# A change to a kernel

A Trainium2 kernel in raw Bass. Each change is traced through the code before it is run; then its result is given, and at the end why.

## The inputs

From the reference program:

~~~python
kernel_name = 'mk_xattn_ffn_d4_seqx_r8_e91ff7'
~~~

The reference program's inputs, by name, type and shape:

~~~text
x: float32 [128, 64, 128]
ctx_1024: float32 [128, 64, 128]
mask_Bx1xSxS2_if1: int32 [128, 1, 64, 64]
mask_Bx1x1xS2_bk0: bool [128, 1, 1, 64]
mask_Bx1xSxS2_ik1: int32 [128, 1, 64, 64]
mask_BxSxS2_ik1: int32 [128, 64, 64]
L0_xattn_W_q: float32 [128, 128]
L0_xattn_b_q: float32 [128]
L0_xattn_W_k: float32 [128, 128]
L0_xattn_b_k: float32 [128]
L0_xattn_W_v: float32 [128, 128]
L0_xattn_b_v: float32 [128]
L0_xattn_W_o: float32 [128, 128]
L0_xattn_b_o: float32 [128]
L0_ffn_gate_w: float32 [128, 8]
L0_ffn_gate_b: float32 [8]
L0_ffn_expert_w: float32 [8, 128, 128]
L0_ffn_expert_b: float32 [8, 128]
L1_xattn_Wq: float32 [128, 128]
L1_xattn_Wk: float32 [128, 128]
L1_xattn_Wv: float32 [128, 128]
L1_xattn_Wo: float32 [128, 128]
L1_xattn_rel_bias: float32 [16, 32]
L1_ffn_gate_w: float32 [2, 128]
L1_ffn_w1: float32 [2, 128, 512]
L1_ffn_b1: float32 [2, 512]
L1_ffn_w2: float32 [2, 512, 128]
L1_ffn_b2: float32 [2, 128]
L1_ffn_sw1: float32 [128, 512]
L1_ffn_sb1: float32 [512]
L1_ffn_sw2: float32 [512, 128]
L1_ffn_sb2: float32 [128]
L2_xattn_Wq: float32 [128, 128]
L2_xattn_bq: float32 [128]
L2_xattn_Wk: float32 [128, 128]
L2_xattn_bk: float32 [128]
L2_xattn_Wv: float32 [128, 128]
L2_xattn_bv: float32 [128]
L2_xattn_Wo: float32 [128, 128]
L2_xattn_bo: float32 [128]
L2_ffn_router_w: float32 [7, 128]
L2_ffn_routing_bias: float32 [7]
L2_ffn_sw1: float32 [352, 128]
L2_ffn_sw2: float32 [128, 352]
L2_ffn_sw3: float32 [352, 128]
L2_ffn_ew1: float32 [7, 352, 128]
L2_ffn_ew2: float32 [7, 128, 352]
L2_ffn_ew3: float32 [7, 352, 128]
L3_xattn_gamma: float32 [128]
L3_xattn_beta: float32 [128]
L3_ffn_Wq: float32 [4, 128, 128]
L3_ffn_bq: float32 [4, 128]
L3_ffn_Wk: float32 [4, 128, 128]
L3_ffn_bk: float32 [4, 128]
L3_ffn_Wv: float32 [4, 128, 128]
L3_ffn_bv: float32 [4, 128]
L3_ffn_Wg1: float32 [128, 128]
L3_ffn_bg1: float32 [128]
L3_ffn_Wg2: float32 [128, 4]
L3_ffn_bg2: float32 [4]
L3_ffn_Wo: float32 [128, 128]
L3_ffn_bo: float32 [128]
~~~

## The kernel

This version passes the check below. Parts that the changes do not touch are left out, as marked.

~~~python
from contextlib import ExitStack
import itertools
import math
import numpy as np
import concourse.bass as bass
from concourse import mybir
ALU = mybir.AluOpType
ACT = mybir.ActivationFunctionType
AX = mybir.AxisListType
F32 = mybir.dt.float32
F32R = mybir.dt.float32r
BF16 = mybir.dt.bfloat16
I32 = mybir.dt.int32
U8 = mybir.dt.uint8
P = 128
S = 64
B2 = 2
H = 16
DH = P // H
RING = 4
# ... lines 21 to 24 left out
def wait(eng, sem, n, last=None):
    if isinstance(n, int):
        if last is not None:
            n = min(n, last)
        if n <= 0:
            return
    eng.wait_ge(sem, n)
# ... lines 32 to 44 left out
def allocate(c, nc, ctx, NT):
    c.nc, c.NT = nc, NT
# ... lines 47 to 52 left out
    c.ident = c.sb("ident", [P, P])
# ... lines 54 to 56 left out
def load_x(c, x_dram, parts, sems, rel=None, first=None):
    NT = c.NT
# ... lines 59 to 61 left out
    with ExitStack() as ctx:
# ... lines 63 to 91 left out
        def _(pool):
            run = chain(pool, made)
            run(pool.memset(c.ident[:, :], 0.0))
            run(pool.affine_select(out=c.ident[:, :], in_=c.ident[:, :], compare_op=ALU.not_equal, fill=1.0,
                                   base=0, pattern=[[-1, P]], channel_multiplier=1))
            run(pool.tensor_copy(c.ident_bf[:, :], c.ident[:, :]))
# ... lines 98 to 137 left out
def spread_relative(sp, rel, spread):
    for b in range(B2):
        sp.dma_start(rel["bias"][S * b:S * b + S, :, :],
                     bass.AP(rel["scratch"].tensor, 0, [[1, S], [2 * S, H], [1, S]])).then_inc(spread, 16)
def split_relative(pool, rel, spread, made):
    bias, high, parts = rel["bias"], rel["high"], rel["parts"]
    pool.wait_ge(spread, 16 * B2)
    pool.tensor_copy(parts[0:S, :, :], bias[0:S, :, :]).then_inc(made, 1)
    pool.tensor_copy(high[S:P, :, :], bias[S:P, :, :]).then_inc(made, 1)
    pool.wait_ge(made, 2)
    pool.tensor_tensor(parts[S:P, :, :], bias[S:P, :, :], high[S:P, :, :], ALU.subtract).then_inc(made, 1)
    pool.wait_ge(made, 3)
class Scales:
# ... lines 151 to 186 left out
    def scalar(self, act):
        c = self.c
        if self.times is not None:
            dst, src, factor = self.times
            act.activation(dst, src, ACT.Copy, scale=factor).then_inc(self.times_made, 1)
# ... lines 192 to 203 left out
        def _(dve):
            scales.vector(dve)
            dve.wait_ge(scales.made, 1)
        @block.scalar
        def _(act):
            scales.scalar(act)
def attention(c, name, sems, w, mask=None, key_mask=False, rel=None, scale=1.0, ctxT=None, q_bias=None, k_bias=None,
# ... lines 211 to 217 stand in the diff
        pb = lambda n, shape: ctx.enter_context(nc.psum_tensor(f"{name}_{n}", shape, F32))
        sem = lambda n: sems(f"{name}_{n}")
        xhat = sb("xhat", [P, RING, P])
        xT = sb("xT", [P, RING, P])
        if moe:
            Wa, Wc = sb("weights_first", [P, RING, B2, 3 * P]), sb("weights_both", [P, RING, B2, 3 * P])
            wa_made, wc_made, stored = sem("wa_made"), sem("wc_made"), sem("stored")
            w_all = w["all"][:, :, :, :].rearrange("p e j n -> p (e j n)")
        ctx_sb = None if moe else sb("ctxT", [P, RING, P])
# ... lines 227 to 229 left out
        On = sb("On", [P, RING, P])
        oT = sb("oT", [P, RING, P])
        less = sb("less_max", [P, 2, H, S])
        PT = sb("probs_T", [P, 2, 8, P])
        Vb = sb("Vblk", [P, RING, B2, 8, 2, DH + 1])
        mx = sb("mx", [P, RING, H])
        rden = sb("rden", [P, RING, H])
        if masked:
            MC = 1 if key_mask else 4
            M_raw = sb("mask_raw", [P, RING, MC, S], U8 if key_mask else I32)
            Mb = sb("mask_bias", [P, RING, MC, S], BF16)
        psS = pb("S", [P, 4, 512])
        psPT = pb("PT", [P, 512])
# ... lines 243 to 249 stand in the diff
        qk_done, qk_kept, v_done, v_kept = sem("qk_done"), sem("qk_kept"), sem("v_done"), sem("v_kept")
        wide_made, mask_made, s_done = sem("wide_made"), sem("mask_made"), sem("s_done")
        max_made, less_made = sem("max_made"), sem("less_made")
        pt0_done, pt1_done, pt0_kept, pt1_kept = sem("pt0_done"), sem("pt1_done"), sem("pt0_kept"), sem("pt1_kept")
        o_done, rden_made, on_made = sem("o_done"), sem("rden_made"), sem("on_made")
        oT_done, oT_kept, y_done = sem("oT_done"), sem("oT_kept"), sem("y_done")
        mask_filled = sem("mask_filled") if key_mask else None
        x_based, x_summed, stats_made, zeroed = sem("x_based"), sem("x_summed"), sem("stats_made"), sem("zeroed")
# ... lines 258 to 272 left out
        def at(i, r, lag):
            u = i - lag
            if not isinstance(u, int) or 0 <= u < NT:
                yield u, (r - lag) % RING
# ... lines 277 to 280 left out
        def _(sp):
            def step(i, r):
# ... lines 283 to 291 left out
                for u, s in at(i, r, 0):
                    if not moe:
                        wait(sp, v_done, u - 3)
                        sp.dma_start(ctx_sb[:, s, :], ctxT[:, bass.ds(u * P, P)]).then_inc(ctx_loaded[s], 16)
# ... lines 296 to 307 left out
            if not moe:
                run_steps(sp, NT, DEPTH, RING, step)
# ... lines 310 to 317 left out
            else:
                for u in range(0, NT, GT):
                    sp.wait_ge(x_summed, u + GT)
# ... lines 321 to 324 left out
        def _(pool):
# ... lines 326 to 332 left out
            def step(i, r):
# ... lines 334 to 337 left out
                if moe:
                    for u, s in at(i, r, 1):
                        wait(pool, xhat_made, u + 1)
                for u, s in at(i, r, 3):
                    wait(pool, qk_kept, u + 1)
# ... lines 343 to 348 left out
                if not moe:
                    for u, s in at(i, r, 0):
                        wait(pool, xT_done, u - 3)
                        scales.ready(pool, u)
                        pool.tensor_scalar(xhat[:, s, :], c.x[:, u, :], c.rstd[:, bass.ds(u, 1)],
                                           c.nmr[:, bass.ds(u, 1)], ALU.mult, ALU.add).then_inc(xhat_made, 1)
# ... lines 355 to 373 left out
            run_steps(pool, NT, DEPTH, RING, step)
# ... lines 375 to 377 left out
        def _(pe):
            def transposed(u, s, half):
                for gj in range(4):
                    h = 8 * half + 2 * gj
                    mm = pe.transpose(psPT[:, P * gj:P * gj + P],
                                      less[:, s % 2, h:h + 2, :].rearrange("p h k -> p (h k)"), c.ident[:, :])
# ... lines 384 to 415 left out
            def weighted(u, s):
                for gj in range(8):
                    for q in (0, 2, 1, 3):
                        rows = slice(32 * q, 32 * q + 32)
                        mm = pe.matmul(psO[rows, 18 * gj:18 * gj + 18], PT[:, s % 2, gj, rows],
                                       Vb[:, s, q // 2, gj].rearrange("p h d -> p (h d)"),
                                       start=gj == 0, stop=True, skip_group_check=True,
                                       tile_position=(0, 32 * q))
                return mm
            def step(i, r):
                if isinstance(i, int) and 2 <= i < 6:
# ... lines 427 to 470 stand in the diff
                    transposed(u, s, 1).then_inc(pt1_done, 1)
            def moe_step(i, r):
                if isinstance(i, int) and 2 <= i < 6:
                    for _ in range(12):
                        pe.matmul(psO[:, 0:P], c.ident_bf[:, :], c.ident_bf[:, :], start=True, stop=True)
                for u, s in at(i, r, 4):
                    wait(pe, qk_kept, u + 2, NT)
                    wait(pe, v_kept, u)
                    for b in range(B2):
                        for h in range(2):
                            mm = pe.matmul(psQKV[S * h:S * h + S, 256 + S * b:256 + S * b + S].rearrange(
# ... lines 482 to 485 left out
                    mm.then_inc(v_done, 1)
                scores(i, r)
                for u, s in at(i, r, 1):
                    wait(pe, xhat_made, u + 1)
                    wait(pe, xT_kept, u)
                    wait(pe, x_summed, u - 6)
# ... lines 492 to 498 stand in the diff
                    transposed(u, s, 0).then_inc(pt0_done, 1)
                for u, s in at(i, r, 2):
                    wait(pe, xT_kept, u + 1)
                    wait(pe, qk_kept, u)
                    wait(pe, v_kept, u - 1)
                    wait(pe, wc_made, u + 1)
                    for o in (0, P):
                        for b in range(B2):
                            mm = pe.matmul(psQKV[:, o + S * b:o + S * b + S], Wc[:, s, b, o:o + P],
                                           xT[:, s, S * b:S * b + S], start=o == 0 and b == 0, stop=True,
                                           skip_group_check=True)
                    mm.then_inc(qk_done, 1)
                for u, s in at(i, r, 6):
                    wait(pe, oT_kept, u)
                    wait(pe, v_kept, u + 1)
                    wait(pe, pt1_kept, u + 1)
                    weighted(u, s).then_inc(o_done, 1)
                for u, s in at(i, r, 7):
# ... lines 517 to 523 stand in the diff
                    transposed(u, s, 1).then_inc(pt1_done, 1)
            run_steps(pe, NT, DEPTH, RING, moe_step if moe else step)
        @block.scalar
# ... lines 527 to 532 stand in the diff
                        _, first_at = nc.values_load_multi_w_load_instructions(
                            moe["at"][0:1, 0, bass.ds(B2 * u, B2)], engines=(mybir.EngineType.Activation,),
                            min_val=0, max_val=3 * 3 * P, skip_runtime_bounds_check_because=IN_RANGE)
                for u, s in at(i, r, 4):
                    if isinstance(u, int) and u == 0:
                        act.wait_ge(zeroed, 3)
                    wait(act, v_done, u + 1)
                    wait(act, o_done, u - 3)
                    for h in range(2):
                        if not moe:
# ... lines 543 to 583 stand in the diff
                    wait(act, wide_made, u - 3)
                    qd, kd = still, flat
                    if moe:
                        for b in range(B2):
                            cols = slice(S * b, S * b + S)
                            act.activation(qd[:, s, cols], psQKV[:, cols], ACT.Identity, scale=scale,
                                           bias=moe["q_bias"][:, bass.ds(B2 * u + b, 1)])
                            last = act.activation(kd[:, s, cols], psQKV[:, P + S * b:P + S * b + S], ACT.Identity,
                                                  bias=moe["k_bias"][:, bass.ds(B2 * u + b, 1)])
                        last.then_inc(qk_kept, 1)
                    elif q_bias is not None:
                        scales.ready(act, u, True)
                        act.activation(qd[:, s, :], psQKV[:, 0:P], ACT.Identity, scale=scale, bias=q_bias)
                        act.activation(kd[:, s, :], psQKV[:, P:2 * P], ACT.Identity, bias=k_bias).then_inc(qk_kept, 1)
                    else:
                        act.activation(qd[:, s, :], psQKV[:, 0:P], ACT.Copy)
                        act.activation(kd[:, s, :], psQKV[:, P:2 * P], ACT.Copy).then_inc(qk_kept, 1)
                if moe:
                    for u, s in at(i, r, 0):
                        act.activation(Wa[:, s, 1, :], w_all[:, bass.ds(first_at[1], 3 * P)], ACT.Copy,
                                       scale=moe["two"][:, 0, bass.ds(B2 * u + 1, 1)]).then_inc(wa_made, 1)
                for u, s in at(i, r, 5):
                    wait(act, pt1_done, u + 1)
                    act.activation(PT[:, s % 2, 4:8, :].rearrange("p g n -> p (g n)"), psPT[:, :], ACT.Exp
                                   ).then_inc(pt1_kept, 1)
                for u, s in at(i, r, 0) if moe else ():
                    wait(act, xT_done, u - 3)
                    act.activation(xhat[:, s, :], c.x[:, u, :], ACT.Identity, bias=c.nmr[:, bass.ds(u, 1)],
                                   scale=c.rstd[:, bass.ds(u, 1)]).then_inc(xhat_made, 1)
            run_steps(act, NT, DEPTH, RING, step)
        @block.vector
        def _(dve):
            if scales:
                scales.vector(dve)
            def step(i, r):
# ... lines 619 to 623 left out
                if moe:
                    for u, s in at(i, r, 1):
# ... lines 626 to 628 left out
                        wait(dve, xT_done, u + 1)
                        wait(dve, v_done, u - 3)
                        dve.tensor_copy(xT[:, s, :], psTY[:, 0:P]).then_inc(xT_kept, 1)
# ... lines 632 to 639 left out
                if moe:
                    for u, s in at(i, r, 1):
                        wait(dve, wa_made, u + 1)
                        for b in range(B2):
                            last = dve.scalar_tensor_tensor(
                                out=Wc[:, s, b, :], in0=w_all[:, bass.ds(second_at[b], 3 * P)],
                                scalar=moe["two"][:, 1, bass.ds(B2 * u + b, 1)], in1=Wa[:, s, b, :],
                                op0=ALU.mult, op1=ALU.add)
# ... lines 648 to 667 stand in the diff
                    for q in chunks_at.get(i, ()):
                        dve.wait_ge(c.landed[q], 16)
                        for t in range(q * CH, q * CH + CH):
                            dve.bn_stats(c.stats[:, t, :], c.x[:, t, :]).then_inc(rest_stats, 1)
                    if i == 8:
                        dve.wait_ge(rest_stats, NT - ready)
                        rest.moments(dve, 0, 0)
# ... lines 675 to 694 left out
            run_steps(dve, NT, DEPTH, RING, step)
            if not moe:
                dve.wait_ge(stats_made, NT)
def linear_attention(c, name, sems, w, mask, scale, ctxT, q_bias, k_bias, v_bias, out_bias, times):
    nc, NT = c.nc, c.NT
    DEPTH = 8
    FILL = 1e-9
    with ExitStack() as ctx:
        sb = lambda n, shape, dt=F32: ctx.enter_context(nc.sbuf_tensor(f"{name}_{n}", shape, dt))
        pb = lambda n, shape: ctx.enter_context(nc.psum_tensor(f"{name}_{n}", shape, F32))
        sem = lambda n: sems(f"{name}_{n}")
        xhat, xT = sb("xhat", [P, RING, P]), sb("xT", [P, RING, P])
        ctx_sb = sb("ctxT", [P, RING, P])
# ... lines 708 to 715 left out
        Q, K, Y = P, 2 * P, P
        ctx_loaded = [sem(f"ctx_loaded{r}") for r in range(RING)]
        mask_loaded = [sem(f"mask_loaded{r}") for r in range(RING)]
        cleared, xhat_made, xT_done, xT_kept = sem("cleared"), sem("xhat_made"), sem("xT_done"), sem("xT_kept")
        v_done, v_kept, qk_done, qk_kept = sem("v_done"), sem("v_kept"), sem("qk_done"), sem("qk_kept")
        wide_made, s_done = sem("wide_made"), sem("s_done")
        filled, w_made, pv_done, pv_kept = sem("filled"), sem("w_made"), sem("pv_done"), sem("pv_kept")
        y_done, x_based, x_summed, stats_made = sem("y_done"), sem("x_based"), sem("x_summed"), sem("stats_made")
        scales = Scales(c, name, sems, times=times)
        def at(i, r, lag):
            u = i - lag
            if not isinstance(u, int) or 0 <= u < NT:
                yield u, (r - lag) % RING
# ... lines 729 to 732 left out
        def _(sp):
            def step(i, r):
                for u, s in at(i, r, 0):
                    wait(sp, qk_done, u - 3)
                    sp.dma_start(ctx_sb[:, s, :], ctxT[:, bass.ds(u * P, P)]).then_inc(ctx_loaded[s], 16)
                    wait(sp, w_made, u - 3)
                    sp.dma_start(M_raw[:, s, :], mask[bass.ds(u * P, P), :]).then_inc(mask_loaded[s], 16)
            run_steps(sp, NT, DEPTH, RING, step)
        @block.gpsimd
        def _(pool):
            pool.memset(Vj[:, :, :], 0.0).then_inc(cleared, 1)
            def step(i, r):
                for u, s in at(i, r, 3):
                    wait(pool, qk_kept, u + 1)
# ... lines 747 to 754 left out
                for u, s in at(i, r, 1):
                    wait(pool, xhat_made, u + 1)
                    pool.tensor_tensor(c.x[:, u, :], c.x[:, u, :], out_bias, ALU.add).then_inc(x_based, 1)
            run_steps(pool, NT, DEPTH, RING, step)
        @block.tensor
        def _(pe):
            def step(i, r):
# ... lines 762 to 775 left out
                for u, s in at(i, r, 2):
                    wait(pe, qk_kept, u)
                for u, s in at(i, r, 1):
                    wait(pe, xhat_made, u + 1)
                    if u == 1:
                        wait(pe, xT_kept, u)
                    pe.transpose(psTQK[:, 0:P], xhat[:, s, :], c.ident[:, :]).then_inc(xT_done, 1)
                for u, s in at(i, r, 6):
                    wait(pe, x_summed, u)
                for u, s in at(i, r, 2):
                    wait(pe, v_kept, u)
                    wait(pe, ctx_loaded[s], turns(u, s))
                    pe.matmul(psVY[:, 0:P], ctx_sb[:, s, :], w["v"][:, 0, :], start=True, stop=True,
                              skip_group_check=True).then_inc(v_done, 1)
                for u, s in at(i, r, 6):
                    if u >= NT - 4:
                        wait(pe, v_kept, NT)
                    wait(pe, pv_kept, u + 1)
                    pe.matmul(psVY[:, Y:Y + P], X[:, s % 2, :], w["o"][:, :], start=True, stop=True,
                              skip_group_check=True).then_inc(y_done, 1)
                for u, s in at(i, r, 2):
                    wait(pe, xT_kept, u + 2, NT)
                    pe.matmul(psTQK[:, K:K + P], w["k"][:, 0, :], ctx_sb[:, s, :], start=True, stop=True,
# ... lines 799 to 801 left out
                for u, s in at(i, r, 5):
                    if u >= NT - 3:
                        wait(pe, v_kept, u + 1)
# ... lines 805 to 813 left out
            run_steps(pe, NT, DEPTH, RING, step)
        @block.scalar
        def _(act):
            scales.scalar(act)
            def step(i, r):
                for u, s in at(i, r, 1):
                    wait(act, xT_done, u + 1)
                    wait(act, qk_done, u - 3)
                    act.activation(xT[:, s, :], psTQK[:, 0:P], ACT.Copy).then_inc(xT_kept, 1)
                for u, s in at(i, r, 0):
                    wait(act, xT_done, u - 3)
                    scales.ready(act, u)
                    act.activation(xhat[:, s, :], c.x[:, u, :], ACT.Identity, bias=c.nmr[:, bass.ds(u, 1)],
                                   scale=c.rstd[:, bass.ds(u, 1)]).then_inc(xhat_made, 1)
                for u, s in at(i, r, 2):
# ... lines 829 to 832 left out
                    act.activation(flat[:, s, :], psTQK[:, Q:Q + P], ACT.Identity, scale=scale, bias=q_bias)
                    act.activation(still[:, s, :], psTQK[:, K:K + P], ACT.Identity, bias=k_bias).then_inc(qk_kept, 1)
                for u, s in at(i, r, 5):
                    wait(act, pv_done, u + 1)
                    wait(act, y_done, u - 1)
                    act.activation(X[:, s % 2, :].rearrange("p (b n) -> p b n", b=B2), psX[:, :, 0:S], ACT.Copy
                                   ).then_inc(pv_kept, 1)
            run_steps(act, NT, DEPTH, RING, step)
        @block.vector
        def _(dve):
            scales.vector(dve)
            def step(i, r):
# ... lines 845 to 852 left out
                for u, s in at(i, r, 6):
                    wait(dve, y_done, u + 1)
                    wait(dve, x_based, u + 1)
                    dve.tensor_tensor(c.x[:, u, :], psVY[:, Y:Y + P], c.x[:, u, :], ALU.add).then_inc(x_summed, 1)
                for u, s in at(i, r, 2):
                    wait(dve, v_done, u + 1)
                    wait(dve, y_done, u - 3)
# ... lines 860 to 865 left out
                    dve.tensor_tensor(diagonal, by_head(psVY[:, 0:P]), by_head(v_bias), ALU.add).then_inc(v_kept, 1)
                for u, s in at(i, r, 7):
                    wait(dve, x_summed, u + 1)
                    dve.bn_stats(c.stats[:, u, :], c.x[:, u, :]).then_inc(stats_made, 1)
            run_steps(dve, NT, DEPTH, RING, step)
            dve.wait_ge(stats_made, NT)
def prepare_relu(c, name, sems, w1, w2, ob, gate, gd):
    nc = c.nc
    with ExitStack() as ctx:
# ... lines 875 to 879 left out
        def _(act):
            act.activation(w1[1], w1[0], ACT.Copy).then_inc(hi_made, 1)
            scales.scalar(act)
            act.activation(w2[1], w2[0], ACT.Copy).then_inc(hi_made, 1)
# ... lines 884 to 899 left out
def products(pe, out, whi, wlo, xhi, xlo, first=True, last=True):
    pe.matmul(out, whi, xlo, start=first, stop=False, skip_group_check=True)
    pe.matmul(out, wlo, xhi, start=False, stop=False, skip_group_check=True)
    return pe.matmul(out, whi, xhi, start=False, stop=last, skip_group_check=True)
GT = 4
N4 = GT * P
class Front:
    def __init__(self, c, name, ctx, sems, extra=0):
        nc = c.nc
        self.c = c
        self.xhat = ctx.enter_context(nc.sbuf_tensor(name + "_xhat", [P, 2, GT, P + extra], F32))
        self.xh = ctx.enter_context(nc.sbuf_tensor(name + "_xh", [P, 2, N4], F32R))
        self.xl = ctx.enter_context(nc.sbuf_tensor(name + "_xl", [P, 2, N4], F32R))
        self.psT = ctx.enter_context(nc.psum_tensor(name + "_psT", [P, N4], F32))
        self.xhat_made, self.xT_done = sems(name + "_xhat_made"), sems(name + "_xT_done")
        self.hi_made, self.lo_made = sems(name + "_xh_made"), sems(name + "_xl_made")
    def vector_norm(self, dve, u, s):
        wait(dve, self.xT_done, u - 1)
        for k in range(GT):
            t = u * GT + k
            last = dve.tensor_scalar(self.xhat[:, s, k, :], self.c.x[:, t, :], self.c.rstd[:, bass.ds(t, 1)],
                                     self.c.nmr[:, bass.ds(t, 1)], ALU.mult, ALU.add)
        last.then_inc(self.xhat_made, 1)
    def scalar_norm(self, act, u, s):
        wait(act, self.xT_done, u - 1)
        for k in range(GT):
            t = u * GT + k
            last = act.activation(self.xhat[:, s, k, :], self.c.x[:, t, :], ACT.Identity,
                                  bias=self.c.nmr[:, bass.ds(t, 1)], scale=self.c.rstd[:, bass.ds(t, 1)])
        last.then_inc(self.xhat_made, 1)
    def tensor_transpose(self, pe, u, s):
        wait(pe, self.xhat_made, u + 1)
        wait(pe, self.lo_made, u)
        for k in range(GT):
            last = pe.transpose(self.psT[:, P * k:P * k + P], self.xhat[:, s, k, :], self.c.ident[:, :])
        last.then_inc(self.xT_done, 1)
    def scalar_hi(self, act, u, s):
        wait(act, self.xT_done, u + 1)
        act.activation(self.xh[:, s, :], self.psT[:, :], ACT.Copy).then_inc(self.hi_made, 1)
# ... lines 939 to 942 left out
    def at(i, r, lag):
        u = i - lag
        if not isinstance(u, int) or 0 <= u < NG:
            yield u, (r - lag) % 2
# ... lines 947 to 957 left out
def gate_logits(c, name, sems, gate, bias, E, r):
    nc, NT, NG = c.nc, c.NT, c.NT // GT
    with ExitStack() as ctx:
        xT = ctx.enter_context(nc.sbuf_tensor(name + "_xT", [P, 2, N4], F32))
        wide = ctx.enter_context(nc.sbuf_tensor(name + "_wide", [P, WIDE], F32))
        rowsT = ctx.enter_context(nc.sbuf_tensor(name + "_rowsT", [P, 2, P], F32))
        psT = ctx.enter_context(nc.psum_tensor(name + "_psT", [P, 2, N4], F32))
# ... lines 965 to 976 left out
        def _(pool):
            widen(pool, wide, gate, E, widened)
            pool.iota(r.xhat[:, :, P:P + 1].bitcast(I32), pattern=[[P, NT], [0, 1]], base=0,
# ... lines 980 to 988 left out
        def _(act):
            for u in range(NG):
                if u == NG // 2:
                    act.wait_ge(w_landed, 16)
                    act.activation(r.shared_hi[:, 0, :], staged[:, :], ACT.Copy).then_inc(w_hi, 1)
                for k in range(GT - 1):
                    t = u * GT + k
                    act.activation(r.xhat[:, t, 0:P], c.x[:, t, :], ACT.Identity, bias=c.nmr[:, t:t + 1],
                                   scale=c.rstd[:, t:t + 1]).then_inc(normed, 1)
        @block.tensor
        def _(pe):
            pe.wait_ge(widened, 2)
            for i in range(NG + 3):
                for u, s in group(i, 1):
                    wait(pe, kept, u - 1)
                    for k in range(GT):
# ... lines 1005 to 1008 left out
                        pe.transpose(psT[:, s, P * k:P * k + P], r.xhat[:, u * GT + k, 0:P], c.ident[:, :]
# ... lines 1010 to 1014 left out
                for u, s in group(i, 3):
                    wait(pe, r_kept, u + 1)
                    pe.transpose(psL[:, u, :], rowsT[:, s, :], c.ident[:, :]).then_inc(l_done, 1)
        @block.vector
        def _(dve):
            for i in range(NG + 3):
                for u, s in group(i, 0):
                    t = u * GT + GT - 1
                    dve.tensor_scalar(r.xhat[:, t, 0:P], c.x[:, t, :], c.rstd[:, t:t + 1], c.nmr[:, t:t + 1],
# ... lines 1024 to 1033 left out
            dve.tensor_tensor(c.logits[:, :, 0:E],
                              psL[:, :, :].rearrange("p u (k e) -> p (u k) e", e=WIDE)[:, :, 0:E],
                              bias.unsqueeze(1).broadcast_to([P, NT, E]), ALU.add).then_inc(l_kept, 1)
# ... lines 1037 to 1045 left out
def chosen_gates(c, name, sems, k, gate, bias, expert_w, expert_b, rel, E=8, THRESHOLD=0.1):
    nc, NT, NG = c.nc, c.NT, c.NT // GT
    CT = P // E
    CG, NC = CT // GT, NT // CT
    STEPS = NG + 8
    with ExitStack() as ctx:
# ... lines 1052 to 1054 left out
        xhat, xT, red = sb("xhat", [P, 2, GT, P]), sb("xT", [P, 2, N4]), sb("red", [P, 2, CT])
        psT = ctx.enter_context(nc.psum_tensor(name + "_psT", [P, 2, N4], F32))
# ... lines 1057 to 1087 left out
        def _(pool):
            widen(pool, wide, gate, E, widened)
            pool.memset(k.eb[:, :, :], 0.0).then_inc(cleared, 1)
            for u in range(NG):
# ... lines 1092 to 1094 left out
                for j in range(GT // 2, GT):
                    t = u * GT + j
                    pool.tensor_scalar(xhat[:, s, j, :], c.x[:, t, :], c.rstd[:, t:t + 1], c.nmr[:, t:t + 1],
# ... lines 1098 to 1102 left out
        def _(act):
            scales.scalar(act)
            for i in range(STEPS):
                for u, s in group(i, 0):
                    wait(act, turned, (u - 1) * GT)
                    scales.ready(act, u)
                    for j in range(GT // 2):
                        t = u * GT + j
                        act.activation(xhat[:, s, j, :], c.x[:, t, :], ACT.Identity, bias=c.nmr[:, t:t + 1],
                                       scale=c.rstd[:, t:t + 1]).then_inc(normed, 1)
                for u, s in group(i, 2):
                    wait(act, kept, u + 1)
                    act.activation(k.xh[:, u * N4:u * N4 + N4], xT[:, s, :], ACT.Copy).then_inc(hi_made, 1)
                for u, s in group(i, 2):
                    wait(act, r_done, u + 1)
                    wait(act, l_done, u - 1)
                    act.activation(rowsT[:, s, :], psR[:, 0:P], ACT.Copy).then_inc(r_kept, 1)
# ... lines 1120 to 1123 left out
                for q in chunk(i, CG + 4):
                    wait(act, less_made, q + 1)
                    act.activation(logits(q), logits(q), ACT.Exp).then_inc(ex_made, 1)
                for q in chunk(i, CG + 7):
                    wait(act, wT_done, q + 1)
                    act.activation(k.wT[:, q, :], psW[:, 0:P], ACT.Copy).then_inc(wT_kept, 1)
        @block.tensor
        def _(pe):
            for i in range(STEPS):
                for u, s in group(i, 1):
                    wait(pe, kept, u - 1)
                    for j in range(GT):
# ... lines 1136 to 1139 left out
                        pe.transpose(psT[:, s, P * j:P * j + P], xhat[:, s, j, :], c.ident[:, :]).then_inc(turned, 1)
# ... lines 1141 to 1156 left out
        def _(dve):
            scales.vector(dve)
            run = chain(dve, gates)
            for i in range(STEPS):
# ... lines 1161 to 1173 left out
                for q in chunk(i, CG + 3):
                    L, R = logits(q), red[:, q % 2, :]
                    wait(dve, l_done, (q + 1) * CG)
                    dve.tensor_tensor(L, psL[:, q, :].rearrange("p (t e) -> p t e", e=WIDE)[:, :, 0:E],
                                      bias.unsqueeze(1).broadcast_to([P, CT, E]), ALU.add).then_inc(added, 1)
# ... lines 1179 to 1199 left out
def soft_moe(c, name, sems, k, later, E=8, HALF=4):
    nc, NT = c.nc, c.NT
    NP, CT = NT // 2, P // E
    with ExitStack() as ctx:
        sem = lambda n: sems(f"{name}_{n}")
        psA = ctx.enter_context(nc.psum_tensor(name + "_psA", [P, 2, HALF, P], F32))
        psD = ctx.enter_context(nc.psum_tensor(name + "_psD", [P, 4, HALF, P], F32))
        psB = ctx.enter_context(nc.psum_tensor(name + "_psB", [P, 2, GT, P], F32))
        parts = ctx.enter_context(nc.sbuf_tensor(name + "_parts", [P, 4, HALF, P], F32))
# ... lines 1209 to 1236 left out
        def _(act):
            for t in range(NT):
                wait(act, a_done, t + 1)
                wait(act, totalled, t // 2 - 1)
                for j in range(HALF):
                    last = act.activation(parts[:, t % 4, j, :], psA[:, t % 2, j, :], ACT.Copy,
                                          scale=c.logits[:, t, HALF + j:HALF + j + 1])
                last.then_inc(parts_made, 1)
# ... lines 1245 to 1294 left out
def routed_relu(c, name, sems, gd, w1, b1, w2, out_bias, sorted_x=None, HC=4):
    nc, NT, NG = c.nc, c.NT, c.NT // GT
    UNITS = 3 * HC
    with ExitStack() as ctx:
        f = Front(c, name, ctx, sems)
        sb = lambda n, shape, dt=F32: ctx.enter_context(nc.sbuf_tensor(f"{name}_{n}", shape, dt))
        pb = lambda n, shape: ctx.enter_context(nc.psum_tensor(f"{name}_{n}", shape, F32))
# ... lines 1302 to 1306 left out
        psD, psH, psY, psO = pb("D", [P, N4]), pb("H", [P, 2, N4]), pb("Y", [P, 2, N4]), pb("O", [P, N4])
# ... lines 1308 to 1310 left out
        used, y_done, y_kept, o_done = sem("used"), sem("y_done"), sem("y_kept"), sem("o_done")
# ... lines 1312 to 1316 left out
        at = steps_of(NG)
# ... lines 1318 to 1325 left out
        def _(pe):
# ... lines 1327 to 1333 left out
            def step(i, r):
                for q in range(UNITS):
# ... lines 1336 to 1348 left out
                    for u, s in at(i, r, 2):
                        if q < 3:
                            second(u, s, q + UNITS - 3)
                        if q == 4:
# ... lines 1353 to 1357 left out
                            mm.then_inc(o_done, 1)
# ... lines 1359 to 1367 left out
        def _(act):
            def step(i, r):
                for q in range(UNITS):
# ... lines 1371 to 1377 left out
                    for u, s in at(i, r, 2):
                        if q == 2:
                            wait(act, used, u * UNITS + UNITS)
                            wait(act, o_done, u - 1)
                            act.activation(ysb[:, s, :], psY[:, s, :], ACT.Identity, bias=out_bias).then_inc(y_kept, 1)
                    for u, s in at(i, r, 0):
                        if q == 0:
                            wait(act, f.xT_done, u - 1)
                        for k in ((0,), (1, 2), (), (3,))[q] if q < 4 else ():
                            t = u * GT + k
                            last = act.activation(f.xhat[:, s, k, :], c.x[:, t, :], ACT.Identity,
                                                  bias=c.nmr[:, bass.ds(t, 1)], scale=c.rstd[:, bass.ds(t, 1)])
                            if k == GT - 1:
                                last.then_inc(f.xhat_made, 1)
# ... lines 1392 to 1417 left out
        def _(dve):
            def step(i, r):
                for q in range(UNITS):
# ... lines 1421 to 1429 left out
                    for u, s in at(i, r, 2):
                        if q == 7:
                            wait(dve, o_done, u + 1)
# ... lines 1433 to 1441 left out
                    for u, s in at(i, r, 1):
                        for at_q, dst, src in ((0, eh, f.xh), (1, el, f.xl)):
                            if q == at_q:
                                last = dve.scalar_tensor_tensor(out=dst[:, s, 0, :], in0=psD[:, :], scalar=0.0,
                                                                in1=src[:, s, :], op0=ALU.is_le, op1=ALU.mult)
                                if q == 1:
                                    last.then_inc(split0, 1)
# ... lines 1449 to 1469 left out
    nc, NT = c.nc, c.NT
# ... lines 1471 to 1479 left out
        before, one = sb("before", [P, P], BF16), sb("one", [P, P], BF16)
# ... lines 1481 to 1576 left out
def swiglu(c, name, sems, r, IP, E):
    nc, NT = c.nc, c.NT
# ... lines 1579 to 1583 left out
    with ExitStack() as ctx:
        f = Front(c, name, ctx, sems, 1)
        sb = lambda n, shape, dt=F32: ctx.enter_context(nc.sbuf_tensor(f"{name}_{n}", shape, dt))
        pb = lambda n, shape: ctx.enter_context(nc.psum_tensor(f"{name}_{n}", shape, F32))
# ... lines 1588 to 1593 left out
        psA, psG, psY, psO = pb("A", [P, 2, N4]), pb("G", [P, 2, N4]), pb("Y", [P, 2, N4]), pb("O", [P, N4])
        a_done, a_kept, h_made = sem("a_done"), sem("a_kept"), sem("h_made")
        hh_made, hl_made, used = sem("hh_made"), sem("hl_made"), sem("used")
        y_kept, o_done, o_kept = sem("y_kept"), sem("o_done"), sem("o_kept")
# ... lines 1598 to 1603 left out
        at = steps_of(NG)
# ... lines 1605 to 1741 left out
        def _(dve):
            def step(i, r_):
# ... lines 1744 to 1768 left out
                for m, u, s in shared_at(i, r_, 4):
                    wait(dve, o_done, u + 1)
                    for k in range(GT):
                        t = m * GT + k
                        last = dve.scalar_tensor_tensor(out=c.x[:, t, :], in0=psO[:, P * k:P * k + P],
# ... lines 1774 to 1833 left out
def gather_attention(c, name, sems, r, ctx_dram, ctxT, mask, gamma, beta, scale):
    nc, NT = c.nc, c.NT
# ... lines 1836 to 1840 left out
    LAST = 20
    with ExitStack() as octx:
        o_all = octx.enter_context(nc.sbuf_tensor(name + "_o_all", [P, NT, P + 1], F32))
        with ExitStack() as ctx:
            sb = lambda n, shape, dt=F32: ctx.enter_context(nc.sbuf_tensor(f"{name}_{n}", shape, dt))
            pb = lambda n, shape: ctx.enter_context(nc.psum_tensor(f"{name}_{n}", shape, F32))
            sem = lambda n: sems(f"{name}_{n}")
            xhat, xT = sb("xhat", [P, RING, P]), sb("xT", [P, RING, P])
# ... lines 1849 to 1857 left out
            psX, psS, psP, psO = (pb("X", [P, 2, 512]), pb("S", [P, 2, 512]), pb("P", [P, 2, 512]),
# ... lines 1859 to 1862 left out
            x_summed, x_stats, scales_made = sem("x_summed"), sem("x_stats"), sem("scales_made")
            xhat_made, xT_done, xT_kept = sem("xhat_made"), sem("xT_done"), sem("xT_kept")
            mb_made, s_done, max_made = sem("mb_made"), sem("s_done"), sem("max_made")
            p_made, pT_done, pT_kept, o_done = sem("p_made"), sem("pT_done"), sem("pT_kept"), sem("o_done")
# ... lines 1867 to 1898 left out
            def at(i, lag):
                if 0 <= i - lag < NT:
                    yield i - lag, (i - lag) % RING
# ... lines 1902 to 2120 left out
def mixture_gates(c, name, sems, wg1, bg1, wg2, bg2, bias_w, moe, scale, E=4, TOP_K=2):
    nc, NT = c.nc, c.NT
    NB = B2 * NT
    with ExitStack() as ctx:
        sb = lambda n, shape, dt=F32: ctx.enter_context(nc.sbuf_tensor(f"{name}_{n}", shape, dt))
        pb = lambda n, shape: ctx.enter_context(nc.psum_tensor(f"{name}_{n}", shape, F32))
        sem = lambda n: sems(f"{name}_{n}")
        mean_of, every, mean_rstd, earlier, place = (moe[n] for n in ("mean_of", "every", "mean_rstd", "earlier",
                                                                       "place"))
# ... lines 2130 to 2134 left out
        at, last, first = sb("at", [NB, E]), sb("last", [NB, 1]), sb("first", [NB, 1])
# ... lines 2136 to 2185 left out
            run(dve.tensor_copy(moe["at"][:, :, :].rearrange("p j b -> p (j b)"), psA[:, 0:2 * NB]))
# ... lines 2187 to 2240 left out
    NT = c.NT
# ... lines 2242 to 2308 left out
                   "bias": sb("rel_bias", [P, H, S]), "high": sb("rel_high", [P, H, S], F32R),
# ... lines 2310 to 2367 left out
                   "earlier": sb("earlier", [B2 * NT, E, E]), "place": sb("place", [B2 * NT, E])}
# ... lines 2369 to 2503 left out
    I = inp["L2_ffn_sw1"].shape[0]
# ... lines 2505 to 2525 left out
~~~

## The check

Each version is built for the chip and then run in the instruction-level simulator with its race detector on. The run must end, and the outputs must be finite and agree with the reference within bounds. A version can fail by a data race, a semaphore race, a deadlock, NaN or inf, wrong values, a read of memory that it has not written, or a refusal by the build. The simulator fills memory that was never written with NaN and refuses most reads of bytes that still belong to an earlier tile.

## Change 1, to the kernel above

~~~diff
--- before.py
+++ after.py
@@ -211,7 +211,8 @@
               v_bias_col=None, out_bias=None, moe=None, out=None, late=(), times=None, ready=None, gates=None,
               split=None):
     nc, NT = c.nc, c.NT
-    DEPTH = 8
+    LAST = 7 if moe else 8
+    DEPTH = LAST + 1
     masked = mask is not None
     with ExitStack() as ctx:
         sb = lambda n, shape, dt=F32: ctx.enter_context(nc.sbuf_tensor(f"{name}_{n}", shape, dt))
@@ -243,7 +244,9 @@
         psTY = pb("TY", [P, 512])
         psQKV = pb("QKV", [P, 512])
         psO = pb("O", [P, 512])
-        ON, Y = 256, 256
+        psV = psQKV[:, 256:384] if moe else psTY[:, 128:256]
+        psOnT = psO[:, 256:384] if moe else psTY[:, 256:384]
+        psY = psTY[:, 256:384] if moe else psO[:, 256:384]
         ctx_loaded = [] if moe else [sem(f"ctx_loaded{r}") for r in range(RING)]
         mask_loaded = [sem(f"mask_loaded{r}") for r in range(RING)] if masked else []
         xhat_made, xT_done, xT_kept = sem("xhat_made"), sem("xT_done"), sem("xT_kept")
@@ -427,44 +430,46 @@
                     for _ in range(12):
                         pe.matmul(psO[:, 0:P], c.ident_bf[:, :], c.ident_bf[:, :], start=True, stop=True)
                 for u, s in at(i, r, 4):
-                    wait(pe, qk_kept, u + 2, NT)
+                    wait(pe, xT_kept, u + 3, NT)
+                    wait(pe, oT_kept, u - 3)
                     wait(pe, v_kept, u)
-                    pe.matmul(psQKV[:, 256:384], ctx_sb[:, s, :], w["v"][:, 0, :], start=True, stop=True,
+                    pe.matmul(psV, ctx_sb[:, s, :], w["v"][:, 0, :], start=True, stop=True,
                               skip_group_check=True).then_inc(v_done, 1)
                 scores(i, r)
                 for u, s in at(i, r, 6):
                     wait(pe, on_made, u)
-                    wait(pe, oT_kept, u - 1)
+                    wait(pe, x_summed, u - 2)
                     wait(pe, v_kept, u + 1)
                     wait(pe, pt1_kept, u + 1)
                     weighted(u, s).then_inc(o_done, 1)
-                for u, s in at(i, r, 7):
-                    wait(pe, on_made, u + 1)
-                    wait(pe, oT_kept, u)
-                    pe.transpose(psO[:, ON:ON + P], On[:, s, :], c.ident[:, :]).then_inc(oT_done, 1)
-                for u, s in at(i, r, 1):
-                    wait(pe, xhat_made, u + 1)
-                    wait(pe, xT_kept, u)
-                    wait(pe, x_summed, u - 6)
-                    pe.transpose(psTY[:, 0:P], xhat[:, s, :], c.ident[:, :]).then_inc(xT_done, 1)
                 for u, s in at(i, r, 5):
                     wait(pe, less_made, u + 1)
                     wait(pe, pt1_kept, u)
                     transposed(u, s, 0).then_inc(pt0_done, 1)
+                for u, s in at(i, r, 7):
+                    wait(pe, on_made, u + 1)
+                    wait(pe, oT_kept, u)
+                    wait(pe, v_kept, u + 4, NT)
+                    pe.transpose(psOnT, On[:, s, :], c.ident[:, :]).then_inc(oT_done, 1)
+                for u, s in at(i, r, 1):
+                    wait(pe, xhat_made, u + 1)
+                    wait(pe, xT_kept, u)
+                    wait(pe, oT_kept, u - 6)
+                    wait(pe, v_kept, u - 2)
+                    pe.transpose(psTY[:, 0:P], xhat[:, s, :], c.ident[:, :]).then_inc(xT_done, 1)
                 for u, s in at(i, r, 2):
                     wait(pe, xT_kept, u + 1)
                     wait(pe, qk_kept, u)
-                    wait(pe, v_kept, u - 1)
                     wait(pe, ctx_loaded[s], turns(u, s, 16))
                     pe.matmul(psQKV[:, 0:P], w["q"][:, 0, :], xT[:, s, :], start=True, stop=True,
                               skip_group_check=True)
                     pe.matmul(psQKV[:, P:2 * P], w["k"][:, 0, :], ctx_sb[:, s, :], start=False, stop=True,
                               skip_group_check=True).then_inc(qk_done, 1)
-                for u, s in at(i, r, 7):
+                for u, s in at(i, r, 8):
                     wait(pe, oT_kept, u + 1)
-                    wait(pe, xT_kept, u + 7, NT)
+                    wait(pe, on_made, u + 2, NT)
                     wait(pe, x_summed, u)
-                    pe.matmul(psTY[:, Y:Y + P], oT[:, s, :], w["o"][:, :], start=True, stop=True,
+                    pe.matmul(psY, oT[:, s, :], w["o"][:, :], start=True, stop=True,
                               skip_group_check=True).then_inc(y_done, 1)
                 for u, s in at(i, r, 5):
                     wait(pe, pt0_kept, u + 1)
@@ -492,7 +497,7 @@
                     pe.transpose(psTY[:, 0:P], xhat[:, s, :], c.ident[:, :]).then_inc(xT_done, 1)
                 for u, s in at(i, r, 7):
                     wait(pe, on_made, u + 1)
-                    pe.transpose(psO[:, ON:ON + P], On[:, s, :], c.ident[:, :]).then_inc(oT_done, 1)
+                    pe.transpose(psOnT, On[:, s, :], c.ident[:, :]).then_inc(oT_done, 1)
                 for u, s in at(i, r, 5):
                     wait(pe, less_made, u + 1)
                     wait(pe, pt1_kept, u)
@@ -517,7 +522,7 @@
                     wait(pe, oT_kept, u + 1)
                     wait(pe, xT_kept, u + 7, NT)
                     wait(pe, x_summed, u)
-                    pe.matmul(psTY[:, Y:Y + P], oT[:, s, :], w["o"][:, :], start=True, stop=True,
+                    pe.matmul(psY, oT[:, s, :], w["o"][:, :], start=True, stop=True,
                               skip_group_check=True).then_inc(y_done, 1)
                 for u, s in at(i, r, 5):
                     wait(pe, pt0_kept, u + 1)
@@ -527,6 +532,12 @@
         def _(act):
             if scales:
                 scales.scalar(act)
+            def first_exp(i, r):
+                for u, s in at(i, r, 5):
+                    wait(act, o_done, u - 1)
+                    wait(act, pt0_done, u + 1)
+                    act.activation(PT[:, s % 2, 0:4, :].rearrange("p g n -> p (g n)"), psPT[:, :], ACT.Exp
+                                   ).then_inc(pt0_kept, 1)
             def step(i, r):
                 if moe:
                     for u, s in at(i, r, 0):
@@ -543,41 +554,40 @@
                             for b in range(B2):
                                 last = act.activation(
                                     Vb[S * h:S * h + S, s, b, :, h, 0:DH],
-                                    psQKV[S * b:S * b + S, 256:384].rearrange(
+                                    psV[S * b:S * b + S, :].rearrange(
                                         "p (g h d) -> p h g d", g=8, h=2)[:, h], ACT.Copy)
                             continue
                         last = act.activation(
                             Vb[S * h:S * h + S, s, :, :, h, 0:DH],
-                            psQKV[S * h:S * h + S, 256:384].rearrange("p (b g d) -> p b g d", b=B2, g=8), ACT.Copy)
+                            psV[S * h:S * h + S, :].rearrange("p (b g d) -> p b g d", b=B2, g=8), ACT.Copy)
                     last.then_inc(v_kept, 1)
                 if moe:
                     for u, s in at(i, r, 0):
                         wait(act, wc_made, u - 3)
                         act.activation(Wa[:, s, 0, :], w_all[:, bass.ds(first_at[0], 3 * P)], ACT.Copy,
                                        scale=moe["two"][:, 0, bass.ds(B2 * u, 1)])
+                if not moe:
+                    first_exp(i, r)
                 for u, s in at(i, r, 7):
                     wait(act, oT_done, u + 1)
                     wait(act, y_done, u - 3)
                     if moe:
                         for b in range(B2):
-                            last = act.activation(oT[:, s, S * b:S * b + S], psO[:, ON + S * b:ON + S * b + S],
+                            last = act.activation(oT[:, s, S * b:S * b + S], psOnT[:, S * b:S * b + S],
                                                   ACT.Identity, bias=moe["v_bias"][:, bass.ds(B2 * u + b, 1)])
                         last.then_inc(oT_kept, 1)
                     elif v_bias_col is not None:
-                        act.activation(oT[:, s, :], psO[:, ON:ON + P], ACT.Identity, bias=v_bias_col
+                        act.activation(oT[:, s, :], psOnT, ACT.Identity, bias=v_bias_col
                                        ).then_inc(oT_kept, 1)
                     else:
-                        act.activation(oT[:, s, :], psO[:, ON:ON + P], ACT.Copy).then_inc(oT_kept, 1)
+                        act.activation(oT[:, s, :], psOnT, ACT.Copy).then_inc(oT_kept, 1)
                 if not moe:
                     for u, s in at(i, r, 1):
                         wait(act, xT_done, u + 1)
                         wait(act, qk_done, u - 3)
                         act.activation(xT[:, s, :], psTY[:, 0:P], ACT.Copy).then_inc(xT_kept, 1)
-                for u, s in at(i, r, 5):
-                    wait(act, o_done, u - 1)
-                    wait(act, pt0_done, u + 1)
-                    act.activation(PT[:, s % 2, 0:4, :].rearrange("p g n -> p (g n)"), psPT[:, :], ACT.Exp
-                                   ).then_inc(pt0_kept, 1)
+                if moe:
+                    first_exp(i, r)
                 for u, s in at(i, r, 2):
                     wait(act, qk_done, u + 1)
                     wait(act, s_done, u - 3)
@@ -648,20 +658,22 @@
                         last.then_inc(wc_made, 1)
                 for u, s in at(i, r, 6):
                     wait(dve, o_done, u + 1)
-                    wait(dve, oT_kept if not moe else oT_done, u if not moe else u - 3)
+                    wait(dve, oT_done, u - 3)
+                    if not moe:
+                        wait(dve, y_done, u - 1)
                     Ov = psO[:, 0:144].rearrange("p (h d) -> p h d", d=DH + 1)
                     dve.reciprocal(rden[:, s, :].unsqueeze(2), Ov[:, :, DH:DH + 1]).then_inc(rden_made, 1)
                     wait(dve, rden_made, u + 1)
                     dve.tensor_tensor(On[:, s, :].rearrange("p (h d) -> p h d", d=DH), Ov[:, :, 0:DH],
                                       rden[:, s, :].unsqueeze(2).broadcast_to([P, H, DH]), ALU.mult
                                       ).then_inc(on_made, 1)
-                for u, s in at(i, r, 7):
+                for u, s in at(i, r, LAST):
                     wait(dve, y_done, u + 1)
                     if out_bias is not None:
                         wait(dve, x_based, u + 1)
-                    dve.tensor_tensor(c.x[:, u, :], psTY[:, Y:Y + P], c.x[:, u, :], ALU.add).then_inc(x_summed, 1)
+                    dve.tensor_tensor(c.x[:, u, :], psY, c.x[:, u, :], ALU.add).then_inc(x_summed, 1)
                 if not moe:
-                    for u, s in at(i, r, 7):
+                    for u, s in at(i, r, LAST):
                         wait(dve, x_summed, u + 1)
                         dve.bn_stats(c.stats[:, u, :], c.x[:, u, :]).then_inc(stats_made, 1)
                 if ready and isinstance(i, int):
~~~

### Trace

1. Hunks in order.
 - `LAST = 7 if moe else 8`, `DEPTH = LAST + 1`: the dense pipeline gains a step.
 - `psV`, `psOnT`, `psY`: in the dense case V moves to psTY 128:256, On-transposed to psTY 256:384 and Y to psO 256:384. In moe all three keep their old columns.
 - PE `step`: waits for V, weighted, On-transpose, xT, QK and Y change. `transposed(u, s, 0)` moves before the On-transpose, and Y moves to lag 8.
 - `moe_step`: names only.
 - ACT: `first_exp` runs before the oT copy when dense and in its old place when moe. Reads use psV and psOnT.
 - DVE: On waits on `oT_done, u - 3` and, dense, `y_done, u - 1`. The sum and bn_stats run at LAST.

2. New names and operands. `psV` and the others are slices of [P, 512] F32 tensors, so each output is 512 bytes per partition, inside a 2 KiB bank. A second slice of such a view (`psV[S * h:S * h + S, :]`) is the form that `Ov[:, :, DH:DH + 1]` already uses. TensorE writes them, and ACT or DVE reads one PSUM input. Legal. SBUF and PSUM sizes do not change.

3. moe path. psV = psQKV 256:384, psOnT = psO 256:384 and psY = psTY 256:384, the former columns. DEPTH is 8, LAST is 7, and the DVE wait is still `oT_done, u - 3`. `first_exp` keeps its old place. Nothing differs in behaviour.

4. Dense psO, with PE step i. weighted(i-6) waits `on_made, u` (On through i-7) and `x_summed, u - 2` = i-8 (Y through i-9). These cover all DVE reads of earlier steps.
 - Y(i-8) is written later in the same step and waits `on_made, u + 2` = i-6, On through i-7 only. Can DVE be reading weighted(i-6) meanwhile? On(i-6) first waits `y_done, u - 1` = i-7, which includes Y(i-8). The reader side closes it.
 - The DVE sum of Y(i-8) follows On(i-6). The next weighted(i-5) waits `on_made` i-5 and `x_summed` i-7, so both are finished.
 - Cycle? On(i-6) needs Y(i-8), which needs On(i-7), `oT_kept` i-7 and `x_summed` i-8, all from step i-1. No cycle. At the tail, `on_made` is capped at NT.

5. Dense psQKV. Only Q and K remain. QK(i-2) waits `qk_kept, u`, so the only earlier reader, ACT, is done. Dropping `v_kept, u - 1` is consistent, because V left this bank. K uses start=False after Q's start=True cleared the bank's bits, so K overwrites. Fine.

6. Dense psTY now has three writers on PE (V, On-transpose, xT) and three copies on ACT. The Trainium skill's PSUM page says that two engines in one bank and quadrant collide even at disjoint columns, reads included, so each write must be ordered against each ACT read of the bank.
 - V(i-4): `xT_kept, u + 3` = i-1 covers xT through i-2; `oT_kept, u - 3` = i-7 covers On-transposes through i-8; `v_kept, u` covers V through i-5. All earlier writes are consumed.
 - On-transpose(i-7): `v_kept, u + 4` = i-3 covers V(i-4), just written; `oT_kept, u` covers i-8. xT(i-2) was covered by V's wait. Closed.

7. xT(i-1) follows the On-transpose in the same PE step. Its waits with u = i-1 are `xhat_made` i, `xT_kept` i-1, `oT_kept, u - 6` = i-7 and `v_kept, u - 2` = i-3. The V wait includes V(i-4). Does the oT wait include On-transpose(i-7)? Tile i-7 raises `oT_kept` to i-6, so a value of i-7 proves only tile i-8. The tile just transposed is not covered.

8. Real numbers, first trip i = 7. PE issues the transpose of On tile 0 into psTY 256:384 and raises `oT_done` to 1. It then reaches xT tile 6: `wait(pe, oT_kept, u - 6)` is n = 0, and `if n <= 0: return` emits nothing. The other waits are `xhat_made` 7, `xT_kept` 6 and `v_kept` 4. PE then writes psTY 0:128. ACT at i = 7 waits `oT_done` 1 and `y_done` -3 (nothing), then reads psTY 256:384 of the same bank. Middle trip i = 20: On-transpose 13 makes `oT_done` 14; xT 19 asks for `oT_kept` 13, while the read of tile 13 yields 14.

9. Could ACT be held from its side, as DVE is in step 4? Before the oT copy, ACT has the V copy (`v_done`, `o_done`), then `first_exp(i, r)` with `o_done` and `pt0_done`. PE issues the work behind those ahead of the On-transpose, so none implies that xT(i-1) has finished. The `xT_done, u + 1` wait comes after the oT copy on ACT.

10. Could PE's other waits imply that ACT finished the oT copy? `v_kept` i-3 is raised by the V copy, earlier in that ACT step; `xT_kept` i-1 comes from the previous ACT step. `xhat_made` i comes from the pool, whose printed gate is `xT_done, u - 3` with the scales. None follows the oT copy(i-7). The replaced `x_summed, u - 6` sufficed before because Y(i-7) was issued after xT in its step; the new writer is issued before it.

11. Remaining places. `first_exp` moved up: `pt0_done` comes from `transposed(u, s, 0)`, which PE issues before the On-transpose, so no cycle. On slot reuse: `oT_done, u - 3` covers tile u-4 in a ring of four. oT reuse: `y_done, u - 3` likewise. `run_steps` is left out, so its loop bounds are not examined.

12. Weighing. The dense path holds one certain gap: the xT write and the oT read in bank psTY, from i = 7, have no ordering on either side. Values would probably survive numerically, since the columns are disjoint, and no cycle appears. The forecast is a PSUM bank conflict reported as a data race.

Verdict before the run: it fails with a data race (chance of passing: 8 in 100).

### Result

The version failed with a data race.

~~~text
PsumBankConflict: PSUM bank conflict (core 0): Activation READ(L0a_TY) and the earlier PE WRITE(L0a_TY) both use PSUM bank 5, partitions 0-31, and nothing orders them: the earlier instruction is PE instruction #250 and engine Activation is only synchronized with PE instructions through #249.
Prior Instruction I-1539 :  PE Matmult wait:S[L0a_v_kept]>=4 out=[dt.float32@L0a_TY_set:[[512, 128], [1, 128]]] in=[dt.float32@ident_set:[[128, 128], [1, 128]], dt.float32@L0a_xhat_set+256:[[512, 128], [1, 128]]] start_tensor_calc=True stop_tensor_calc=True is_transpose=True tile_size=(128, 128) tile_position=(0, 0)  update:S[L0a_xT_done]++1
Current Instruction I-7465 : ACT Activation wait:S[L0a_oT_done]>=1 out=[dt.float32@L0a_oT_set:[[512, 128], [1, 128]]] in=[dt.float32@L0a_TY_set+256:[[512, 128], [1, 128]], dt.float32@L0a_w_bv_set:[[1, 128], [1, 1]], 1, 0] func=ActivationFunctionType.Identity  update:S[L0a_oT_kept]++1
~~~

## Trying a fix

Steps 7 and 8 found this. Instruction I-1539 is xT of tile 6: `v_kept` >= 4 is u - 2, and `xhat_set+256` is slot 2. Activation I-7465 reads `L0a_TY` after `oT_done` >= 1, PE #249; xT is #250. PE's xT must wait `oT_kept` u - 5, proving On tile u - 6 read.

~~~diff
--- before.py
+++ after.py
@@ -455,5 +455,5 @@
                     wait(pe, xhat_made, u + 1)
                     wait(pe, xT_kept, u)
-                    wait(pe, oT_kept, u - 6)
+                    wait(pe, oT_kept, u - 5)
                     wait(pe, v_kept, u - 2)
                     pe.transpose(psTY[:, 0:P], xhat[:, s, :], c.ident[:, :]).then_inc(xT_done, 1)
~~~

With u = i - 1 the wait asks for i - 6, so the copy of On tile i - 7 ends before xT writes the bank; the first trip emits a wait for 1. That copy needs only V, `pt0_done` and the On-transpose from this step, all issued earlier on PE, so no cycle is visible. The remaining risk is a hidden cycle through left-out DVE lines, where On now waits for Y, or another conflict first exposed now. Chance of passing: 85 in 100.

The patched version passed the check.

The pass confirms that `u - 5` orders xT behind the oT read and brings no deadlock; the patched version was not run on a chip. It cures the fault, giving up the overlap of xT with ACT's oT copy of the tile transposed just before it. The try's "must wait `oT_kept` u - 5" is too strong: the pair needs an order, and one set from ACT's side could also serve.

## Why change 1 failed

The deciding rule is the one on the Trainium skill's PSUM page: a TensorE write and a ScalarE read in one bank and quadrant collide at disjoint columns too. If the two overlapped on a chip, it would raise `PSUM_COLLISION` and the read could return wrong data (not run). In the kernel before the change, On-transpose stood in psO, while Y(i-7) followed xT in psTY and waited `wait(pe, xT_kept, u + 7, NT)`.

The trace in hindsight. Steps 7 and 8 decided it, and the message confirms the pair they named. Step 9's search of the ACT side and step 10's of PE's other waits hold as well.

Step 12 is false for a chip where it says "Values would probably survive numerically, since the columns are disjoint": the PSUM page reports colliding reads returning wrong data at disjoint columns too. The bank schedules of steps 4 to 6 meet no objection in the patched version, which passed; the left-out `run_steps` rests unexamined.

To carry over. When an output moves into a PSUM bank shared with other writers, order each access to that bank against every access that another engine makes in the same bank and quadrant, from one side or the other, and recheck each wait's tile count against the issue order within the step.
